# A change to a kernel

A Trainium2 kernel in raw Bass. Each change is traced through the code before it is run; then its result is given, and at the end why.

## The inputs

From the reference program:

~~~python
kernel_name = 'mk_vit_tower_d1_tok_img768_r4_f3a22c'
~~~

The reference program's inputs, by name, type and shape:

~~~text
x: float32 [8, 3, 96, 96]
L0_tok_w: float32 [192, 3, 8, 8]
L0_tok_b: float32 [192]
L0_attn_W_in: float32 [192, 902]
L0_attn_conv_w: float32 [512, 4]
L0_attn_conv_b: float32 [512]
L0_attn_dt_bias: float32 [6]
L0_attn_A_log: float32 [6]
L0_attn_D: float32 [6]
L0_attn_norm_w: float32 [384]
L0_attn_W_out: float32 [384, 192]
L0_ffn_ln1_w: float32 [192]
L0_ffn_ln1_b: float32 [192]
L0_ffn_ln2_w: float32 [192]
L0_ffn_ln2_b: float32 [192]
L0_ffn_attn_qkv_w: float32 [192, 576]
L0_ffn_attn_qkv_b: float32 [576]
L0_ffn_attn_proj_w: float32 [192, 192]
L0_ffn_attn_proj_b: float32 [192]
L0_ffn_w_g: float32 [192, 8]
L0_ffn_exp_fc_w: float32 [8, 192, 768]
L0_ffn_exp_fc_b: float32 [8, 1, 768]
L0_ffn_exp_proj_w: float32 [8, 768, 192]
L0_ffn_exp_proj_b: float32 [8, 1, 192]
~~~

## The kernel

This version passes the check below. Parts that the changes do not touch are left out, as marked.

~~~python
from contextlib import ExitStack
import concourse.bass as bass
from concourse import mybir
ALU = mybir.AluOpType
ACT = mybir.ActivationFunctionType
F32 = mybir.dt.float32
BF16 = mybir.dt.bfloat16
I32 = mybir.dt.int32
AX = mybir.AxisListType
IMAGES = 8
CHANNELS, SIDE, PATCH = 3, 96, 8
GRID = SIDE // PATCH
TOKENS = GRID * GRID
T = TOKENS // 2
TILES = 2 * IMAGES
D = 192
HALF = D // 2
NTOK = IMAGES * TOKENS
D_INNER = 2 * D
HEADS, HEAD = 6, 64
STATE = 64
NCH = (D_INNER + 2 * STATE) // 128
TAPS = 4
D_PROJ = 2 * D_INNER + 2 * STATE + HEADS
AHEADS, AHEAD = 12, 16
PAD = 32
GROUPS = AHEADS // 4
EXPERTS = 8
CAP = 360
CHUNK = CAP // 3
FF = 4 * D
FT = FF // 128
ROW = D + EXPERTS + 1
GATE0, TOKCOL = D, D + EXPERTS
SLOTS = EXPERTS * CAP
OUT_OF_RANGE = 8192.0
EPS = 1e-5
QMAX = 127.0
MAGIC = 12582912.0
assert CAP == int(2 * 1.25 * NTOK // EXPERTS) and CAP % 2 == 0 and NTOK == TILES * T
def tower(nc, a, out):
    with ExitStack() as ctx:
        def sb(name, shape, dt=F32):
            return ctx.enter_context(nc.sbuf_tensor(name, shape, dt))
        def over(arena, at, shape, dt=F32):
            names = "abcdef"[:len(shape) - 1]
            size = 1
            for n in shape[1:]:
                size *= n
            end = at + (size if dt == F32 else size // 2)
            view = arena[0:shape[0], at:end]
            if dt != F32:
                view = view.bitcast(dt)
            return view.rearrange(f"p ({' '.join(names)}) -> p {' '.join(names)}", **dict(zip(names, shape[1:]))), end
        def sem(name):
            return ctx.enter_context(nc.semaphore(name))
        xslots = nc.dram_tensor("xslots", [SLOTS, ROW], F32, kind="Internal").ap()
        ysum = nc.dram_tensor("ysum", [NTOK + CAP, D], F32, kind="Internal").ap()
        ps = ctx.enter_context(nc.psum_tensor("ps", [128, 8, 512], F32))
# ... lines 60 to 62 left out
        probs, n = over(arena_p, 0, [T, GROUPS, 4, 3, T])
        probsT, _ = over(arena_p, n, [T, GROUPS, 4, 3, T])
# ... lines 65 to 77 left out
        xd, _ = over(arena_q, 0, [T, TILES, ROW])
        ident = sb("ident", [128, 128])
        identb = sb("identb", [128, 128], BF16)
        r_le_t = sb("r_le_t", [T, T], BF16)
        r_gt_s = sb("r_gt_s", [T, T], BF16)
        r_lt_t = sb("r_lt_t", [T, T], BF16)
        onesb = sb("onesb", [T, T], BF16)
        onecol = sb("onecol", [128, 1])
        sumrow = sb("sumrow", [128, 128])
        causal = sb("causal", [T, 3, T])
        maskneg = sb("maskneg", [T, 3, T], BF16)
        minus_half = sb("minus_half", [T, TILES])
        revw = sb("revw", [T, TILES, EXPERTS])
        restart = sb("restart", [T, EXPERTS * 2 * TILES])
        win = sb("win", [HALF, 2, D_PROJ])
# ... lines 93 to 106 left out
        vb = sb("vb", [T, D])
# ... lines 108 to 153 left out
        yg = sb("yg", [128, 3, TOKENS])
        ysq = sb("ysq", [128, 3, TOKENS])
        msq = sb("msq", [T, 2])
        rms = sb("rms", [T, 2])
        xh = sb("xh", [T, 2, 2, D])
        xT = sb("xT", [HALF, 2, TOKENS])
        qs = sb("qs", [128, GROUPS, TOKENS])
        ks = sb("ks", [128, GROUPS, TOKENS])
        vaug = sb("vaug", [T, 2, AHEADS, PAD])
        smax = sb("smax", [T, 3, 4, 2])
        rden = sb("rden", [128, GROUPS, TOKENS])
        pvs = yg
        att = ysq
        x1 = sb("x1", [T, 2, D])
        xh2 = sb("xh2", [T, 2, D])
        x2 = sb("x2", [T, 2, D])
        x2T = sb("x2T", [HALF, 2, TOKENS])
        base = sb("base", [T, 2, D])
        lg = sb("lg", [T, TILES, EXPERTS])
        top = sb("top", [T, 2, TILES])
# ... lines 174 to 180 left out
        before = sb("before", [T, EXPERTS, 2 * TILES])
# ... lines 182 to 193 left out
        fill = sb("fill", [CHUNK, 3, ROW])
# ... lines 195 to 261 left out
        s_xT = sem("s_xT")
        s_q1 = sem("s_q1")
        s_k1 = sem("s_k1")
        s_q2 = sem("s_q2")
        s_k2 = sem("s_k2")
        s_v = sem("s_v")
        s_vaug = sem("s_vaug")
        s_s = sem("s_s")
        s_sub = sem("s_sub")
        s_exp = sem("s_exp")
        s_pT = sem("s_pT")
        s_pTe = sem("s_pTe")
        s_pv = sem("s_pv")
        s_ao = sem("s_ao")
        s_pvs = sem("s_pvs")
        s_sel = sem("s_sel")
        s_pr = sem("s_pr")
        s_x1 = sem("s_x1")
        s_base = sem("s_base")
        s_based = sem("s_based")
        s_var2 = sem("s_var2")
        s_rstd2 = sem("s_rstd2")
# ... lines 284 to 287 left out
        s_lgp = sem("s_lgp")
        s_lg = sem("s_lg")
        s_ln_step = sem("s_ln_step")
        s_max_step = sem("s_max_step")
        s_x1_step = sem("s_x1_step")
        s_ao_step = sem("s_ao_step")
        s_hot = sem("s_hot")
        s_pre = sem("s_pre")
        s_slot = sem("s_slot")
        s_pd = sem("s_pd")
        s_pe = sem("s_pe")
        s_gate = sem("s_gate")
        s_r_step = sem("s_r_step")
# ... lines 301 to 317 left out
        s_ex = [sem("s_ex0"), sem("s_ex1")]
        def bc(ap, n):
            return ap.unsqueeze(len(ap.shape)).to_broadcast(list(ap.shape) + [n])
        def bc_at(ap, at, n):
            v = ap.unsqueeze(at)
            s = list(v.shape)
            s[at] = n
            return v.to_broadcast(s)
        def imgs(t, i):
            return t[:, bass.ds(i * 2, 2), :]
        def tile(t, i, j):
            return t[:, bass.ds(i * 2 + j, 1), :].rearrange("t o d -> t (o d)")
        def run_slots(eng, slot):
            slot(0, 0, True, False)
            with eng.Fori(1, IMAGES - 2, 2) as i:
                slot(i, 1, False, False)
                slot(i + 1, 0, False, False)
            slot(7, 1, False, True)
        class Chain:
            def __init__(self, eng, s, i, per):
                self.eng, self.s, self.i, self.per, self.n = eng, s, i, per, 0
            def __call__(self, ins):
                self.n += 1
                ins.then_inc(self.s, 1)
                self.eng.wait_ge(self.s, self.i * self.per + self.n)
            def close(self):
                assert self.n == self.per, (self.n, self.per)
        block = ctx.enter_context(nc.Block())
        NPAR, NPART = 6, 14
        @block.sync
        def _(sp):
            def load(dst, src, s):
                sp.dma_start(dst, src).then_inc(s, 16)
# ... lines 351 to 372 left out
            def load_weights(e, p):
                load(fcw[:, p, :, :], a["L0_ffn_exp_fc_w"][e].rearrange("(c p) f -> p c f", p=HALF), s_ew[p])
                load(pjw[:, p, :, :], a["L0_ffn_exp_proj_w"][e].rearrange("(f p) d -> p f d", p=128), s_ew[p])
# ... lines 376 to 386 left out
            def load_rows(e, p):
                load(xs[:, p, :, :], xslots[bass.ds(e * CAP, CAP), :].rearrange("(c p) n -> p c n", p=CHUNK), s_ex[p])
# ... lines 389 to 404 left out
        def _(act):
            def load(dst, src, s):
                act.dma_start(dst, src).then_inc(s, 16)
            act_f = nc.scalar.activation
            for c in range(2):
                load(xin[:, c, NTOK // 2:], a["patches"][c * HALF:(c + 1) * HALF, NTOK // 2:], s_x)
            load(win_tok[:], a["patch_w"].rearrange("(c p) d -> p c d", p=HALF), s_w)
            for dst, name in ((tokb, "L0_tok_b"), (dtb, "L0_attn_dt_bias"), (alog, "L0_attn_A_log"),
                              (ln2w, "L0_ffn_ln2_w"), (ln2b, "L0_ffn_ln2_b"), (projb, "L0_ffn_attn_proj_b")):
                load(dst[:], a[name].rearrange("(o d) -> o d", o=1).to_broadcast(list(dst.shape)), s_w)
            act.wait_ge(s_w, 16 * 7)
            act_f(aexp[:], alog[:], ACT.Exp).then_inc(s_aexp, 1)
            act.wait_ge(s_rnd, 1)
            act_f(wqT[:].rearrange("p c k -> p (c k)"), rndw[:], ACT.Copy, bias=-MAGIC)
            act_f(xqT[:].rearrange("p c t -> p (c t)"), rnd, ACT.Copy, bias=-MAGIC).then_inc(s_q, 1)
            for b in range(IMAGES):
                act.wait_ge(s_hnT, b + 1)
                act_f(hnT[:, :, b * TOKENS:(b + 1) * TOKENS],
                      ps[0:HALF, b % 2, 0:2 * TOKENS].rearrange("k (c t) -> k c t", c=2), ACT.Copy).then_inc(s_hnTe, 1)
            act.wait_ge(s_dtT, 1)
            act_f(dtT[:].rearrange("h (n t) -> h n t", n=3), ps[0:HEADS, 2:5, 0:NTOK // 3], ACT.Copy).then_inc(s_dtTe, 1)
            act.wait_ge(s_dabs, 1)
            act_f(dexp[:], dabs[:], ACT.Exp, scale=-1.0).then_inc(s_dexp, 1)
            act.wait_ge(s_donep, 1)
            act_f(dlog[:], donep[:], ACT.Ln).then_inc(s_dlog, 1)
            def square(m):
                act.wait_ge(s_yg, m + 1)
                act_f(ysq[:], yg[:], ACT.Square).then_inc(s_ysq, 1)
            def ssm_slot(i, p, first, last):
                act.wait_ge(s_proj, i * 3 + 2)
                act.wait_ge(s_conv, i)
                act_f(xpad[:, 0:3, TAPS - 1:], ps[:, 1, 0:3 * TOKENS].rearrange("k (c t) -> k c t", c=3), ACT.Copy)
                act_f(xpad[:, 3, TAPS - 1:], ps[:, 2, 0:TOKENS], ACT.Copy).then_inc(s_xpad, 1)
                act.wait_ge(s_seg, i + 1)
                act.wait_ge(s_mix, i)
                act_f(decay[:].rearrange("s k h t -> s k (h t)"), ps[0:T, 5:8, 0:HEADS * T], ACT.Exp).then_inc(s_decay, 1)
                if not first:
                    square(i - 1)
                act.wait_ge(s_proj, i * 3 + 3)
                act_f(sz[:, p, :, :].rearrange("k c t -> k (c t)"), ps[:, 0, 0:3 * TOKENS], ACT.Silu).then_inc(s_z, 1)
                act.wait_ge(s_conv, i + 1)
                act_f(xc[:, p, :, :], conv[:], ACT.Silu).then_inc(s_xc, 1)
            run_slots(act, ssm_slot)
            square(IMAGES - 1)
            act.wait_ge(s_part, 16 * NPART)
            def enter_T(m):
                act.wait_ge(s_xhT, m + 1)
                for c in range(2):
                    ins = act_f(xT[:, c, :], ps[0:HALF, 4, c * TOKENS:(c + 1) * TOKENS], ACT.Identity,
                                bias=ln1b[:, c:c + 1], scale=ln1w[:, c:c + 1])
                ins.then_inc(s_xT, 1)
            def weighted(m):
                act.wait_ge(s_pv, m + 1)
                act_f(pvs[:].rearrange("p c t -> p (c t)"), ps[:, 7, 0:GROUPS * TOKENS], ACT.Copy).then_inc(s_pvs, 1)
            def att_x2(m):
                act.wait_ge(s_x2T, m + 1)
                act_f(x2T[:], ps[0:HALF, 4, 0:2 * TOKENS].rearrange("k (c t) -> k c t", c=2), ACT.Copy).then_inc(s_x2Te, 1)
            def logits(m):
                act.wait_ge(s_lgp, m + 1)
                act_f(imgs(lg, m), ps[0:T, 4, 0:2 * EXPERTS].rearrange("t (j e) -> t j e", j=2), ACT.Copy).then_inc(s_lg, 1)
            def att_slot(i, p, first, last):
                if not first:
                    weighted(i - 1)
                act.wait_ge(s_q1, i + 1)
                for c in range(GROUPS):
                    ins = act_f(qs[:, c, :], ps[:, 5, c * TOKENS:(c + 1) * TOKENS], ACT.Identity, bias=qkb[:, 0, c:c + 1])
                ins.then_inc(s_q2, 1)
                for r in range(3):
                    act.wait_ge(s_sub, i * 3 + (r + 1))
                    act_f(probs[:, r], probs[:, r], ACT.Exp).then_inc(s_exp, 1)
                    act.wait_ge(s_pT, i * 3 + (r + 1))
                    act_f(probsT[:, r].rearrange("s (b g) k t -> s b (g k t)", b=2),
                          ps[0:T, 5:7, 0:6 * T], ACT.Copy).then_inc(s_pTe, 1)
                    if r == 1 and not last:
                        enter_T(i + 1)
                if not first:
                    att_x2(i - 1)
                    logits(i - 1)
            enter_T(0)
            run_slots(act, att_slot)
            weighted(IMAGES - 1)
            att_x2(IMAGES - 1)
            logits(IMAGES - 1)
            act.wait_ge(s_pd, 1)
            act_f(pexp[:], pdiff[:], ACT.Exp).then_inc(s_pe, 1)
            def exp_slot(e, p, first, last):
                for f in range(FT):
                    if f == 0:
                        act.wait_ge(s_pj, e)
                    act.wait_ge(s_fc, e * FT + (f + 1))
                    act_f(hid[:, f, :], ps[:, 2 + (2 * p + f) % 4, 0:CAP], ACT.Gelu,
                          bias=fcb[:, bass.ds(e * FT + f, 1)]).then_inc(s_gelu, 1)
            run_slots(act, exp_slot)
        @block.gpsimd
        def _(pool):
# ... lines 500 to 507 left out
            g.memset(restart[:], 1.0)
            g.memset(fill[:], 0.0)
            g.memset(onesb[:], 1.0)
            g.memset(onecol[:], 1.0)
            g.memset(minus_half[:], -0.5)
            g.memset(xpad[:, :, 0:TAPS - 1], 0.0)
            g.memset(vaug[:], 1.0)
            g.memset(wqk[:], 0.0)
            g.memset(projw[:], 0.0)
            g.memset(sumrow[:], 0.0)
            g.memset(qkb[:], 0.0).then_inc(s_padb, 1)
            pool.wait_ge(s_padb, 1)
            for m in (ident, identb):
                g.affine_select(out=m[:], in_=m[:], compare_op=ALU.not_equal, fill=1.0, base=0,
                                pattern=[[-1, 128]], channel_multiplier=1)
            g.affine_select(out=sumrow[:], in_=sumrow[:], compare_op=ALU.not_equal, fill=1.0, base=-AHEAD,
                            pattern=[[-PAD, 4], [0, PAD]], channel_multiplier=1)
            g.affine_select(out=r_le_t[:], in_=r_le_t[:], compare_op=ALU.is_ge, fill=0.0, base=0,
                            pattern=[[1, T]], channel_multiplier=-1)
            g.affine_select(out=r_gt_s[:], in_=r_gt_s[:], compare_op=ALU.is_gt, fill=0.0, base=0,
                            pattern=[[-1, T]], channel_multiplier=1)
            g.affine_select(out=r_lt_t[:], in_=r_lt_t[:], compare_op=ALU.is_gt, fill=0.0, base=0,
                            pattern=[[1, T]], channel_multiplier=-1)
            g.affine_select(out=causal[:, 0:3:2, :], in_=causal[:, 0:3:2, :], compare_op=ALU.is_ge, fill=0.0,
                            base=0, pattern=[[0, 2], [1, T]], channel_multiplier=-1)
            g.affine_select(out=maskneg[:, 0:3:2, :], in_=maskneg[:, 0:3:2, :], compare_op=ALU.is_ge, fill=-1e30,
# ... lines 534 to 553 left out
            for k in range(2):
                for c in range(2):
                    src = wqkv[:, c, k * D:(k + 1) * D].rearrange("p (h d) -> p h d", d=AHEAD)
                    g.tensor_scalar(wqk[:, c, k, :, 0:AHEAD], src, 1.0 if k else scale, None, ALU.mult)
            g.tensor_scalar(qkb[:, 0, :], qkb[:, 0, :], scale, None, ALU.mult).then_inc(s_prep, 1)
            def pow_rms(m):
                pool.wait_ge(s_msq, m + 1)
                g.tensor_tensor(rms[:], msq[:], minus_half[:, 0:2], ALU.pow).then_inc(s_rms, 1)
            pool.wait_ge(s_as, 1)
            def ssm_slot(i, p, first, last):
                pool.wait_ge(s_seg, i)
                for k in range(3):
                    ins = g.tensor_tensor(amask[:, k], bc_at(bc_at(r_le_t[:], 1, HEADS), 1, 2),
                                          bc(asplit[:, k, bass.ds(i * 2, 2), :], T), ALU.mult)
                ins.then_inc(s_amask, 1)
                if not first:
                    pow_rms(i - 1)
            run_slots(pool, ssm_slot)
            pow_rms(IMAGES - 1)
            def rstd_ln(i):
                for n in range(2):
                    pool.wait_ge(s_var1, i * 2 + (n + 1))
                    g.tensor_tensor(rstd[:], veps[:], minus_half[:, 0:2], ALU.pow).then_inc(s_rstd1, 1)
            def after_attention(m):
                pool.wait_ge(s_x1, m + 1)
                pool.wait_ge(s_based, (m + 1) * 16)
                g.tensor_tensor(base[:], x1[:], imgs(h, m), ALU.add).then_inc(s_base, 1)
                pool.wait_ge(s_var2, m + 1)
                g.tensor_tensor(rstd[:], veps[:], minus_half[:, 0:2], ALU.pow).then_inc(s_rstd2, 1)
                pool.wait_ge(s_x2, m + 1)
                g.tensor_copy(xd[:, bass.ds(m * 2, 2), 0:D], x2[:]).then_inc(s_xd, 1)
            rstd_ln(0)
            g.iota(xd[:, :, TOKCOL].bitcast(I32), pattern=[[T, TILES]], base=0, channel_multiplier=1).then_inc(s_tokcol, 1)
            def att_slot(i, p, first, last):
                if not last:
                    rstd_ln(i + 1)
                if not first:
                    after_attention(i - 1)
            run_slots(pool, att_slot)
            after_attention(IMAGES - 1)
            pool.wait_ge(s_gate, 1)
            pool.wait_ge(s_slot, 1)
            pool.wait_ge(s_xd, IMAGES)
            pool.wait_ge(s_tokcol, 1)
# ... lines 598 to 603 left out
            pool.wait_ge(s_based, 16 * (IMAGES + 1))
            def exp_slot(e, p, first, last):
                pool.wait_ge(s_relay, e)
                pool.wait_ge(s_og, e + 1)
                pool.wait_ge(s_add, e * 48)
                g.tensor_tensor(sparep[:], onecol[0:1, :], onecol[0:1, :], ALU.mult).then_inc(s_relay, 1)
                for c in range(3):
                    g.indirect_dma_start(out=ysum[:, :],
                                         out_offset=bass.IndirectOffsetOnAxis(
                                             ap=xs[:, p, c, TOKCOL:TOKCOL + 1].bitcast(I32), axis=0),
                                         in_=og[:, p, c, :], in_offset=None, compute_op=ALU.add).then_inc(s_add, 16)
            run_slots(pool, exp_slot)
        @block.vector
        def _(dve):
            v = nc.vector
            dve.wait_ge(s_x, 16 * 4)
            v.tensor_reduce(absmax[0:HALF, 0:1], xin.rearrange("x c t -> x (c t)"), AX.X, ALU.max,
                            apply_absolute_value=True).then_inc(s_absmax, 1)
            dve.wait_ge(s_w, 16 * 7)
            v.tensor_reduce(absmax[0:HALF, 1:2], win_tok[:].rearrange("p j k -> p (j k)"), AX.X, ALU.max,
                            apply_absolute_value=True).then_inc(s_absmax, 1)
            dve.wait_ge(s_absall, 1)
            link = Chain(dve, s_a0, 0, 99)
# ... lines 627 to 653 left out
            for j in range(TILES):
                v.tensor_scalar(hn[:, j, :], h[:, j, :], mv_all[:, j, 0:1], rstd_all[:, j:j + 1],
                                ALU.subtract, ALU.mult).then_inc(s_hn, 1)
            dve.wait_ge(s_dtp, 1)
            link(v.tensor_tensor(dpre[:], ps[0:T, 5, 0:TILES * HEADS].rearrange("t (j h) -> t j h", h=HEADS),
# ... lines 659 to 680 left out
            def gate_y(m, q):
                step = Chain(dve, s_y_step, m, 1)
                dve.wait_ge(s_y, m + 1)
                for c in range(3):
                    ins = v.scalar_tensor_tensor(out=yg[:, c, :], in0=xc[:, q, c, :], scalar=dskip[:, c:c + 1],
                                                 in1=ps[:, 3, c * TOKENS:(c + 1) * TOKENS], op0=ALU.mult, op1=ALU.add)
                step(ins)
                v.tensor_tensor(yg[:], yg[:], sz[:, q], ALU.mult).then_inc(s_yg, 1)
            def residual(m):
                dve.wait_ge(s_wo, m + 1)
                v.tensor_scalar(msq[:], ps[0:T, 4, 400:402], 1.0 / D_INNER, EPS, ALU.mult, ALU.add).then_inc(s_msq, 1)
                dve.wait_ge(s_rms, m + 1)
                for j in range(2):
                    ins = v.scalar_tensor_tensor(out=tile(h, m, j), in0=ps[0:T, 4, j * D:(j + 1) * D],
                                                 scalar=rms[:, j:j + 1], in1=tile(h, m, j), op0=ALU.mult, op1=ALU.add)
                ins.then_inc(s_h1, 1)
            def ssm_slot(i, p, first, last):
                step = Chain(dve, s_conv_step, i, TAPS - 1)
                dve.wait_ge(s_xpad, i + 1)
# ... lines 700 to 725 left out
                dve.wait_ge(s_decay, i + 1)
                v.tensor_tensor(mix[:, p], decay[:], bc_at(cbm[:], 2, HEADS), ALU.mult).then_inc(s_mix, 1)
            run_slots(dve, ssm_slot)
            gate_y(IMAGES - 1, 1)
            residual(IMAGES - 1)
            def spread(step, src, s_var_):
                v.memset(spare[:], 0.0)
                v.bn_stats(stats[:, 0, :], src(0))
                step(v.bn_stats(stats[:, 1, :], src(1)))
                v.memset(spare[:], 0.0)
                v.bn_aggr(mv[:, 0, :], stats[:, 0, :])
                step(v.bn_aggr(mv[:, 1, :], stats[:, 1, :]))
                v.tensor_scalar_add(veps[:], mv[:, :, 1], EPS).then_inc(s_var_, 1)
            def normalise(src, dst, s_rstd_, count):
                dve.wait_ge(s_rstd_, count)
                for j in range(2):
                    ins = v.tensor_scalar(dst(j), src(j), mv[:, j, 0:1], rstd[:, j:j + 1], ALU.subtract, ALU.mult)
                return ins
            def enter(i, p):
                step = Chain(dve, s_ln_step, i, 5)
                spread(step, lambda j: tile(h, i, j), s_var1)
                step(normalise(lambda j: tile(h, i, j), lambda j: tile(u, i, j), s_rstd1, i * 2 + 1))
                spread(step, lambda j: tile(u, i, j), s_var1)
                normalise(lambda j: tile(u, i, j), lambda j: xh[:, p, j, :], s_rstd1, i * 2 + 2).then_inc(s_xh, 1)
                step.close()
            def softmax_shift(step, i, r):
                dve.wait_ge(s_s, i * 3 + (r + 1))
                if r < 2:
                    sc = ps[0:T, 2 * r:2 * r + 2, 0:6 * T].rearrange("t b (c s) -> t b c s", c=2)
                    own, both = sc[:, :, :, 0:T], sc[:, :, :, T:3 * T]
                    top4 = smax[:, r].rearrange("t (b c) j -> t b c j", b=2)
                    to = probs[:, r].rearrange("t (b c) k s -> t b c (k s)", b=2)
                else:
                    own, both, top4 = ps[0:T, 0:4, 0:T], ps[0:T, 0:4, T:3 * T], smax[:, r]
                    to = probs[:, r].rearrange("t g k s -> t g (k s)")
                v.tensor_reduce(top4[..., 0], own, AX.X, ALU.max)
                step(v.tensor_reduce(top4[..., 1], both, AX.X, ALU.max))
                v.tensor_tensor(to[..., 0:T], own, bc(top4[..., 0], T), ALU.subtract)
                v.tensor_tensor(to[..., T:3 * T], both, bc(top4[..., 1], 2 * T), ALU.subtract).then_inc(s_sub, 1)
            def attended(m):
                step = Chain(dve, s_ao_step, m, 1)
                dve.wait_ge(s_sel, m + 1)
                step(v.reciprocal(rden[:].rearrange("p c t -> p (c t)"), ps[:, 4, 0:GROUPS * TOKENS]))
                v.tensor_tensor(att[:], pvs[:], rden[:], ALU.mult).then_inc(s_ao, 1)
            def after_attention(m, between=None):
                step = Chain(dve, s_x1_step, m, 5)
                dve.wait_ge(s_pr, m + 1)
                step(v.tensor_tensor(x1[:], ps[0:T, 4, 0:2 * D].rearrange("t (j d) -> t j d", j=2),
                                     bc_at(projb[:], 1, 2), ALU.add))
                v.tensor_tensor(x1[:], x1[:], imgs(u, m), ALU.add).then_inc(s_x1, 1)
                dve.wait_ge(s_x1, m + 1)
                spread(step, lambda j: x1[:, j, :], s_var2)
                if between:
                    between()
                step(normalise(lambda j: x1[:, j, :], lambda j: xh2[:, j, :], s_rstd2, m + 1))
                step(v.tensor_tensor(xh2[:], xh2[:], bc_at(ln2w[:], 1, 2), ALU.mult))
                v.tensor_tensor(x2[:], xh2[:], bc_at(ln2b[:], 1, 2), ALU.add).then_inc(s_x2, 1)
                step.close()
            def att_slot(i, p, first, last):
                if not last:
                    enter(i + 1, 1 - p)
                dve.wait_ge(s_k1, i + 1)
                v.tensor_tensor(ks[:], ps[:, 6, 0:GROUPS * TOKENS].rearrange("p (c t) -> p c t", c=GROUPS),
                                bc(qkb[:, 1, :], TOKENS), ALU.add).then_inc(s_k2, 1)
                dve.wait_ge(s_v, i + 1)
                v.tensor_tensor(vaug[:, :, :, 0:AHEAD],
                                ps[0:T, 7, 0:2 * D].rearrange("t (j h d) -> t j h d", j=2, d=AHEAD),
                                bc_at(vb[:], 1, 2).rearrange("t j (h d) -> t j h d", d=AHEAD), ALU.add).then_inc(s_vaug, 1)
                if not first:
                    attended(i - 1)
                step = Chain(dve, s_max_step, i, 3)
                softmax_shift(step, i, 0)
                softmax_shift(step, i, 1)
                if first:
                    softmax_shift(step, i, 2)
                else:
                    after_attention(i - 1, lambda: softmax_shift(step, i, 2))
                step.close()
            dve.wait_ge(s_prep, 1)
            dve.wait_ge(s_part, 16 * NPART)
            dve.wait_ge(s_h1, IMAGES)
            enter(0, 0)
            run_slots(dve, att_slot)
            attended(IMAGES - 1)
            after_attention(IMAGES - 1)
            link = Chain(dve, s_r_step, 0, 99)
            dve.wait_ge(s_lg, IMAGES)
            src = lg
            for k in range(2):
# ... lines 815 to 819 left out
                if k == 0:
                    link(v.scalar_tensor_tensor(out=lg2[:], in0=hotb[:, 0], scalar=-3e38, in1=lg[:],
                                                op0=ALU.mult, op1=ALU.add))
                    src = lg2
            v.tensor_tensor(pdiff[:], top[:, 1, :], top[:, 0, :], ALU.subtract).then_inc(s_pd, 1)
            dve.wait_ge(s_pre, 1)
            prev = ps[0:T, 0, 0:2 * TILES * EXPERTS].rearrange("t (n e) -> t e n", e=EXPERTS)
# ... lines 827 to 846 left out
            link(v.tensor_tensor(g2[:], hotb[:, 1], bc(p2[:], EXPERTS), ALU.mult))
            v.tensor_tensor(xd[:, :, GATE0:GATE0 + EXPERTS], g1[:], g2[:], ALU.add).then_inc(s_gate, 1)
            def rows_out(e, p):
                dve.wait_ge(s_et, e + 1)
                for c in range(2):
                    ins = v.tensor_copy(xsT[:, p, c, :], ps[0:HALF, c, 0:CAP])
                ins.then_inc(s_ete, 1)
            rows_out(0, 0)
            dve.wait_ge(s_moeb, 16)
            def exp_slot(e, p, first, last):
                if not last:
                    rows_out(e + 1, 1 - p)
# ... lines 859 to 861 left out
                v.tensor_tensor(ob[:, 0:2, :], ps[0:CHUNK, 6, 0:2 * D].rearrange("s (c d) -> s c d", c=2),
                                bc_at(bias, 1, 2), ALU.add)
                v.tensor_tensor(ob[:, 2, :], ps[0:CHUNK, 7, 0:D], bias, ALU.add).then_inc(s_ob, 1)
                dve.wait_ge(s_ob, e + 1)
                dve.wait_ge(s_relay, e)
# ... lines 867 to 871 left out
        def _(pe):
# ... lines 873 to 906 left out
            def scan_out(m, q):
# ... lines 908 to 924 left out
                ins.then_inc(s_wo, 1)
            def ssm_slot(i, p, first, last):
                pe.wait_ge(s_dtx, i)
                pe.wait_ge(s_cbm, i)
                def project(bank, n, c0):
                    for c in range(n):
                        w = (c0 + c) * 128
                        for k in range(2):
                            ins = mm(ps[:, bank, c * TOKENS:(c + 1) * TOKENS], win[:, k, w:w + 128],
                                     hnT[:, k, bass.ds(i * TOKENS, TOKENS)], start=k == 0, stop=k == 1)
                    ins.then_inc(s_proj, 1)
# ... lines 936 to 959 left out
                mm(ps[0:T, 2, TOKENS:2 * TOKENS], xc[0:STATE, p, 3, 0:T], cT[:, :], start=True, stop=True)
                mm(ps[0:T, 2, 2 * TOKENS:2 * TOKENS + T], xc[0:STATE, p, 3, T:TOKENS], cT[:, T:TOKENS],
                   start=True, stop=True).then_inc(s_cb, 1)
            run_slots(pe, ssm_slot)
            scan_out(IMAGES - 1, 1)
            pe.wait_ge(s_prep, 1)
            pe.wait_ge(s_part, 16 * NPART)
            pe.wait_ge(s_h1, IMAGES)
            def weight_sums(m):
                pe.wait_ge(s_pvs, m + 1)
                mm(ps[:, 4, 0:GROUPS * TOKENS], sumrow[:], pvs[:].rearrange("p c t -> p (c t)"), start=True, stop=True
                   ).then_inc(s_sel, 1)
            def att_project(m):
                pe.wait_ge(s_ao, m + 1)
                for j in range(2):
                    for c in range(GROUPS):
                        ins = mm(ps[0:T, 4, j * D:(j + 1) * D], att[:, c, j * T:(j + 1) * T], projw[:, c, :],
                                 start=c == 0, stop=c == GROUPS - 1)
                ins.then_inc(s_pr, 1)
            def enter_T(m, p):
                pe.wait_ge(s_xh, m + 1)
                for c in range(2):
                    for j in range(2):
                        at = c * TOKENS + j * T
                        ins = tr(ps[0:HALF, 4, at:at + T], xh[:, p, j, c * HALF:(c + 1) * HALF], ident[0:T, 0:T])
                ins.then_inc(s_xhT, 1)
            def router_T(m):
                pe.wait_ge(s_x2, m + 1)
                for c in range(2):
                    for j in range(2):
                        at = c * TOKENS + j * T
                        ins = tr(ps[0:HALF, 4, at:at + T], x2[:, j, c * HALF:(c + 1) * HALF], ident[0:T, 0:T])
                ins.then_inc(s_x2T, 1)
            def router(m):
                pe.wait_ge(s_x2Te, m + 1)
                for j in range(2):
                    for c in range(2):
                        ins = mm(ps[0:T, 4, j * EXPERTS:(j + 1) * EXPERTS], x2T[:, c, j * T:(j + 1) * T], wg[:, c, :],
                                 start=c == 0, stop=c == 1)
                ins.then_inc(s_lgp, 1)
            rounds = [[(2 * r + n // 2, n % 2) for n in range(4)] for r in range(2)] + [[(n, 2) for n in range(4)]]
            def att_slot(i, p, first, last):
# ... lines 1002 to 1004 left out
                for k in range(2):
                    for c in range(GROUPS):
                        for f in range(2):
                            w = wqk[:, f, k, 4 * c:4 * c + 4, :].rearrange("p h d -> p (h d)")
                            ins = mm(ps[:, 5 + k, c * TOKENS:(c + 1) * TOKENS], w, xT[:, f, :], start=f == 0, stop=f == 1)
                    ins.then_inc(s_k1 if k else s_q1, 1)
                if not first:
                    pe.wait_ge(s_pvs, i)
                for j in range(2):
                    for f in range(2):
                        ins = mm(ps[0:T, 7, j * D:(j + 1) * D], xT[:, f, j * T:(j + 1) * T], wqkv[:, f, 2 * D:3 * D],
                                 start=f == 0, stop=f == 1)
                ins.then_inc(s_v, 1)
                if not first:
                    weight_sums(i - 1)
                def scores(r):
                    heads = 2 if r < 2 else 1
                    for bank in sorted({g for g, c in rounds[r]}):
                        mm(ps[0:T, bank, 0:heads * 3 * T].rearrange("t (c s) -> t c s", c=heads), identb[0:T, 0:T],
                           bc_at(maskneg[:].rearrange("t k s -> t (k s)"), 1, heads), start=True, stop=False)
                    for g, c in rounds[r]:
                        quad = slice(PAD * g, PAD * g + PAD)
                        at = c * 3 * T if r < 2 else 0
                        mm(ps[0:T, g, at:at + T], qs[quad, c, 0:T], ks[quad, c, 0:T], start=False, stop=False)
                        ins = mm(ps[0:T, g, at + T:at + 3 * T], qs[quad, c, T:TOKENS], ks[quad, c, :],
                                 start=False, stop=heads == 1 or c == 1)
                    ins.then_inc(s_s, 1)
                def turn(r):
                    pe.wait_ge(s_exp, i * 3 + (r + 1))
                    if r:
                        pe.wait_ge(s_pTe, i * 3 + r)
                    for n in range(4):
                        for k in range(3):
                            at = ((n % 2) * 3 + k) * T
                            ins = tr(ps[0:T, 5 + n // 2, at:at + T], probs[:, r, n, k, :], ident[0:T, 0:T])
                    ins.then_inc(s_pT, 1)
                def weigh(r):
                    pe.wait_ge(s_pTe, i * 3 + (r + 1))
                    for g, c in sorted(rounds[r], key=lambda head: head[1]):
                        n = rounds[r].index((g, c))
                        quad = slice(PAD * g, PAD * g + PAD)
                        at = c * TOKENS
                        mm(ps[quad, 7, at:at + TOKENS], vaug[:, 0, 4 * c + g, :],
                           probsT[:, r, n, 0:2, :].rearrange("s k t -> s (k t)"), start=True, stop=False)
                        ins = mm(ps[quad, 7, at + T:at + TOKENS], vaug[:, 1, 4 * c + g, :], probsT[:, r, n, 2, :],
                                 start=False, stop=True)
                    if r == 2:
                        ins.then_inc(s_pv, 1)
                pe.wait_ge(s_q2, i + 1)
                pe.wait_ge(s_k2, i + 1)
                scores(0)
                scores(1)
                if not first:
                    att_project(i - 1)
                turn(0)
                pe.wait_ge(s_sub, i * 3 + 2)
                scores(2)
                pe.wait_ge(s_vaug, i + 1)
                weigh(0)
                turn(1)
                if not first:
                    pe.wait_ge(s_x1, i)
                if not last:
                    enter_T(i + 1, 1 - p)
                weigh(1)
                turn(2)
                if not last:
                    pe.wait_ge(s_xT, i + 2)
                if not first:
                    router_T(i - 1)
                weigh(2)
                if not first:
                    router(i - 1)
            enter_T(0, 0)
            run_slots(pe, att_slot)
            weight_sums(IMAGES - 1)
            att_project(IMAGES - 1)
            pe.wait_ge(s_x1, IMAGES)
            router_T(IMAGES - 1)
            router(IMAGES - 1)
            pe.wait_ge(s_pd, 1)
            hot = hotb[:].rearrange("t k j e -> t (k j e)")
            mm(ps[0:T, 0, 0:2 * TILES * EXPERTS], r_lt_t[:], hot, start=True, stop=True)
            mm(ps[0:T, 1, 0:2 * TILES * EXPERTS], onesb[:], hot, start=True, stop=True).then_inc(s_pre, 1)
            def rows_in(e, p, n):
                pe.wait_ge(s_ex[p], n * 16)
                for c in range(2):
                    for k in range(3):
                        ins = tr(ps[0:HALF, c, k * CHUNK:(k + 1) * CHUNK], xs[:, p, k, c * HALF:(c + 1) * HALF],
                                 ident[0:CHUNK, 0:CHUNK])
                ins.then_inc(s_et, 1)
            pe.wait_ge(s_slot, 1)
            rows_in(0, 0, 1)
            def exp_slot(e, p, first, last):
                half = 1 if first else 4 if last else None
                n = half if half else (e + (1 if p else 2)) // 2
# ... lines 1101 to 1133 left out
_INS = ["x", "L0_tok_w", "L0_tok_b", "L0_attn_W_in", "L0_attn_conv_w", "L0_attn_conv_b", "L0_attn_dt_bias",
# ... lines 1135 to 1138 left out
_OUTS = [((IMAGES, TOKENS, D), "float32")]
def kernel(**inputs):
# ... lines 1141 to 1146 left out
    for name, x in _layouts({n: inputs[n] for n in _INS}).items():
        x = _np.ascontiguousarray(x)
        arrays[f"in_{name}_dram"] = x
        aps[name] = nc.dram_tensor(f"in_{name}_dram", x.shape, _mybir.dt.from_np(x.dtype), kind="ExternalInput").ap()
    shape, dtype = _OUTS[0]
    out = nc.dram_tensor("out_0_dram", shape, _mybir.dt.from_np(_np.dtype(dtype)), kind="ExternalOutput").ap()
# ... lines 1153 to 1156 left out
~~~

## The check

Each version is built for the chip and then run in the instruction-level simulator with its race detector on. The run must end, and the outputs must be finite and agree with the reference within bounds. A version can fail by a data race, a semaphore race, a deadlock, NaN or inf, wrong values, a read of memory that it has not written, or a refusal by the build. The simulator fills memory that was never written with NaN and refuses most reads of bytes that still belong to an earlier tile.

## Change 1, to the kernel above

~~~diff
--- before.py
+++ after.py
@@ -83,7 +83,6 @@
         r_lt_t = sb("r_lt_t", [T, T], BF16)
         onesb = sb("onesb", [T, T], BF16)
         onecol = sb("onecol", [128, 1])
-        sumrow = sb("sumrow", [128, 128])
         causal = sb("causal", [T, 3, T])
         maskneg = sb("maskneg", [T, 3, T], BF16)
         minus_half = sb("minus_half", [T, TILES])
@@ -159,10 +158,12 @@
         xT = sb("xT", [HALF, 2, TOKENS])
         qs = sb("qs", [128, GROUPS, TOKENS])
         ks = sb("ks", [128, GROUPS, TOKENS])
-        vaug = sb("vaug", [T, 2, AHEADS, PAD])
+        vpad = sb("vpad", [T, 2, AHEADS, PAD])
         smax = sb("smax", [T, 3, 4, 2])
-        rden = sb("rden", [128, GROUPS, TOKENS])
-        pvs = yg
+        sneg = sb("sneg", [T, 3, 4, 2])
+        psums = sb("psums", [T, 3, 4, 2])
+        rden = sb("rden", [T, 3, 4, 2])
+        rdenb = yg
         att = ysq
         x1 = sb("x1", [T, 2, D])
         xh2 = sb("xh2", [T, 2, D])
@@ -265,16 +266,18 @@
         s_q2 = sem("s_q2")
         s_k2 = sem("s_k2")
         s_v = sem("s_v")
-        s_vaug = sem("s_vaug")
+        s_vpad = sem("s_vpad")
         s_s = sem("s_s")
-        s_sub = sem("s_sub")
+        s_max = sem("s_max")
         s_exp = sem("s_exp")
         s_pT = sem("s_pT")
         s_pTe = sem("s_pTe")
         s_pv = sem("s_pv")
         s_ao = sem("s_ao")
-        s_pvs = sem("s_pvs")
-        s_sel = sem("s_sel")
+        s_psum = sem("s_psum")
+        s_rden = sem("s_rden")
+        s_rdenp = sem("s_rdenp")
+        s_rdenb = sem("s_rdenb")
         s_pr = sem("s_pr")
         s_x1 = sem("s_x1")
         s_base = sem("s_base")
@@ -291,6 +294,7 @@
         s_max_step = sem("s_max_step")
         s_x1_step = sem("s_x1_step")
         s_ao_step = sem("s_ao_step")
+        s_rden_step = sem("s_rden_step")
         s_hot = sem("s_hot")
         s_pre = sem("s_pre")
         s_slot = sem("s_slot")
@@ -453,9 +457,9 @@
                     ins = act_f(xT[:, c, :], ps[0:HALF, 4, c * TOKENS:(c + 1) * TOKENS], ACT.Identity,
                                 bias=ln1b[:, c:c + 1], scale=ln1w[:, c:c + 1])
                 ins.then_inc(s_xT, 1)
-            def weighted(m):
-                act.wait_ge(s_pv, m + 1)
-                act_f(pvs[:].rearrange("p c t -> p (c t)"), ps[:, 7, 0:GROUPS * TOKENS], ACT.Copy).then_inc(s_pvs, 1)
+            def spread_inverses(m):
+                act.wait_ge(s_rdenp, m + 1)
+                act_f(rdenb[:].rearrange("p c t -> p (c t)"), ps[:, 0, 0:GROUPS * TOKENS], ACT.Copy).then_inc(s_rdenb, 1)
             def att_x2(m):
                 act.wait_ge(s_x2T, m + 1)
                 act_f(x2T[:], ps[0:HALF, 4, 0:2 * TOKENS].rearrange("k (c t) -> k c t", c=2), ACT.Copy).then_inc(s_x2Te, 1)
@@ -463,26 +467,36 @@
                 act.wait_ge(s_lgp, m + 1)
                 act_f(imgs(lg, m), ps[0:T, 4, 0:2 * EXPERTS].rearrange("t (j e) -> t j e", j=2), ACT.Copy).then_inc(s_lg, 1)
             def att_slot(i, p, first, last):
-                if not first:
-                    weighted(i - 1)
                 act.wait_ge(s_q1, i + 1)
                 for c in range(GROUPS):
                     ins = act_f(qs[:, c, :], ps[:, 5, c * TOKENS:(c + 1) * TOKENS], ACT.Identity, bias=qkb[:, 0, c:c + 1])
                 ins.then_inc(s_q2, 1)
-                for r in range(3):
-                    act.wait_ge(s_sub, i * 3 + (r + 1))
-                    act_f(probs[:, r], probs[:, r], ACT.Exp).then_inc(s_exp, 1)
+                def weights(r):
+                    act.wait_ge(s_max, i * 3 + (r + 1))
+                    for n in range(4):
+                        bank, at = (2 * r + n // 2, n % 2 * 3 * T) if r < 2 else (n, 0)
+                        act_f(probs[:, r, n, 0, :], ps[0:T, bank, at:at + T], ACT.Exp, bias=sneg[:, r, n, 0:1])
+                        ins = act_f(probs[:, r, n, 1:3, :].rearrange("t k s -> t (k s)"),
+                                    ps[0:T, bank, at + T:at + 3 * T], ACT.Exp, bias=sneg[:, r, n, 1:2])
+                    ins.then_inc(s_exp, 1)
+                def turned(r):
                     act.wait_ge(s_pT, i * 3 + (r + 1))
                     act_f(probsT[:, r].rearrange("s (b g) k t -> s b (g k t)", b=2),
                           ps[0:T, 5:7, 0:6 * T], ACT.Copy).then_inc(s_pTe, 1)
-                    if r == 1 and not last:
-                        enter_T(i + 1)
+                weights(0)
+                weights(1)
+                turned(0)
+                if not last:
+                    enter_T(i + 1)
+                turned(1)
+                weights(2)
+                turned(2)
+                spread_inverses(i)
                 if not first:
                     att_x2(i - 1)
                     logits(i - 1)
             enter_T(0)
             run_slots(act, att_slot)
-            weighted(IMAGES - 1)
             att_x2(IMAGES - 1)
             logits(IMAGES - 1)
             act.wait_ge(s_pd, 1)
@@ -511,17 +525,14 @@
             g.memset(onecol[:], 1.0)
             g.memset(minus_half[:], -0.5)
             g.memset(xpad[:, :, 0:TAPS - 1], 0.0)
-            g.memset(vaug[:], 1.0)
+            g.memset(vpad[:], 0.0)
             g.memset(wqk[:], 0.0)
             g.memset(projw[:], 0.0)
-            g.memset(sumrow[:], 0.0)
             g.memset(qkb[:], 0.0).then_inc(s_padb, 1)
             pool.wait_ge(s_padb, 1)
             for m in (ident, identb):
                 g.affine_select(out=m[:], in_=m[:], compare_op=ALU.not_equal, fill=1.0, base=0,
                                 pattern=[[-1, 128]], channel_multiplier=1)
-            g.affine_select(out=sumrow[:], in_=sumrow[:], compare_op=ALU.not_equal, fill=1.0, base=-AHEAD,
-                            pattern=[[-PAD, 4], [0, PAD]], channel_multiplier=1)
             g.affine_select(out=r_le_t[:], in_=r_le_t[:], compare_op=ALU.is_ge, fill=0.0, base=0,
                             pattern=[[1, T]], channel_multiplier=-1)
             g.affine_select(out=r_gt_s[:], in_=r_gt_s[:], compare_op=ALU.is_gt, fill=0.0, base=0,
@@ -585,10 +596,10 @@
             rstd_ln(0)
             g.iota(xd[:, :, TOKCOL].bitcast(I32), pattern=[[T, TILES]], base=0, channel_multiplier=1).then_inc(s_tokcol, 1)
             def att_slot(i, p, first, last):
+                if not first:
+                    after_attention(i - 1)
                 if not last:
                     rstd_ln(i + 1)
-                if not first:
-                    after_attention(i - 1)
             run_slots(pool, att_slot)
             after_attention(IMAGES - 1)
             pool.wait_ge(s_gate, 1)
@@ -748,25 +759,32 @@
                 spread(step, lambda j: tile(u, i, j), s_var1)
                 normalise(lambda j: tile(u, i, j), lambda j: xh[:, p, j, :], s_rstd1, i * 2 + 2).then_inc(s_xh, 1)
                 step.close()
-            def softmax_shift(step, i, r):
+            def maxima(i, r):
+                step = Chain(dve, s_max_step, i * 3 + r, 1)
                 dve.wait_ge(s_s, i * 3 + (r + 1))
                 if r < 2:
                     sc = ps[0:T, 2 * r:2 * r + 2, 0:6 * T].rearrange("t b (c s) -> t b c s", c=2)
                     own, both = sc[:, :, :, 0:T], sc[:, :, :, T:3 * T]
                     top4 = smax[:, r].rearrange("t (b c) j -> t b c j", b=2)
-                    to = probs[:, r].rearrange("t (b c) k s -> t b c (k s)", b=2)
                 else:
                     own, both, top4 = ps[0:T, 0:4, 0:T], ps[0:T, 0:4, T:3 * T], smax[:, r]
-                    to = probs[:, r].rearrange("t g k s -> t g (k s)")
                 v.tensor_reduce(top4[..., 0], own, AX.X, ALU.max)
                 step(v.tensor_reduce(top4[..., 1], both, AX.X, ALU.max))
-                v.tensor_tensor(to[..., 0:T], own, bc(top4[..., 0], T), ALU.subtract)
-                v.tensor_tensor(to[..., T:3 * T], both, bc(top4[..., 1], 2 * T), ALU.subtract).then_inc(s_sub, 1)
+                v.tensor_scalar(sneg[:, r], smax[:, r], -1.0, None, ALU.mult).then_inc(s_max, 1)
+            def weight_sums(i, r):
+                dve.wait_ge(s_exp, i * 3 + (r + 1))
+                v.tensor_reduce(psums[:, r, :, 0], probs[:, r, :, 0, :], AX.X, ALU.add)
+                return v.tensor_reduce(psums[:, r, :, 1], probs[:, r, :, 1:3, :].rearrange("t g k s -> t g (k s)"),
+                                       AX.X, ALU.add)
+            def inverses(i):
+                step = Chain(dve, s_rden_step, i, 1)
+                step(weight_sums(i, 2))
+                v.reciprocal(rden[:], psums[:]).then_inc(s_rden, 1)
             def attended(m):
-                step = Chain(dve, s_ao_step, m, 1)
-                dve.wait_ge(s_sel, m + 1)
-                step(v.reciprocal(rden[:].rearrange("p c t -> p (c t)"), ps[:, 4, 0:GROUPS * TOKENS]))
-                v.tensor_tensor(att[:], pvs[:], rden[:], ALU.mult).then_inc(s_ao, 1)
+                dve.wait_ge(s_pv, m + 1)
+                dve.wait_ge(s_rdenb, m + 1)
+                v.tensor_tensor(att[:].rearrange("p c t -> p (c t)"), ps[:, 7, 0:GROUPS * TOKENS],
+                                rdenb[:].rearrange("p c t -> p (c t)"), ALU.mult).then_inc(s_ao, 1)
             def after_attention(m, between=None):
                 step = Chain(dve, s_x1_step, m, 5)
                 dve.wait_ge(s_pr, m + 1)
@@ -784,23 +802,26 @@
             def att_slot(i, p, first, last):
                 if not last:
                     enter(i + 1, 1 - p)
+                if not first:
+                    attended(i - 1)
                 dve.wait_ge(s_k1, i + 1)
                 v.tensor_tensor(ks[:], ps[:, 6, 0:GROUPS * TOKENS].rearrange("p (c t) -> p c t", c=GROUPS),
                                 bc(qkb[:, 1, :], TOKENS), ALU.add).then_inc(s_k2, 1)
                 dve.wait_ge(s_v, i + 1)
-                v.tensor_tensor(vaug[:, :, :, 0:AHEAD],
+                v.tensor_tensor(vpad[:, :, :, 0:AHEAD],
                                 ps[0:T, 7, 0:2 * D].rearrange("t (j h d) -> t j h d", j=2, d=AHEAD),
-                                bc_at(vb[:], 1, 2).rearrange("t j (h d) -> t j h d", d=AHEAD), ALU.add).then_inc(s_vaug, 1)
-                if not first:
-                    attended(i - 1)
-                step = Chain(dve, s_max_step, i, 3)
-                softmax_shift(step, i, 0)
-                softmax_shift(step, i, 1)
+                                bc_at(vb[:], 1, 2).rearrange("t j (h d) -> t j h d", d=AHEAD), ALU.add).then_inc(s_vpad, 1)
+                maxima(i, 0)
+                maxima(i, 1)
+                def third():
+                    weight_sums(i, 0)
+                    weight_sums(i, 1)
+                    maxima(i, 2)
                 if first:
-                    softmax_shift(step, i, 2)
+                    third()
                 else:
-                    after_attention(i - 1, lambda: softmax_shift(step, i, 2))
-                step.close()
+                    after_attention(i - 1, third)
+                inverses(i)
             dve.wait_ge(s_prep, 1)
             dve.wait_ge(s_part, 16 * NPART)
             dve.wait_ge(s_h1, IMAGES)
@@ -965,10 +986,6 @@
             pe.wait_ge(s_prep, 1)
             pe.wait_ge(s_part, 16 * NPART)
             pe.wait_ge(s_h1, IMAGES)
-            def weight_sums(m):
-                pe.wait_ge(s_pvs, m + 1)
-                mm(ps[:, 4, 0:GROUPS * TOKENS], sumrow[:], pvs[:].rearrange("p c t -> p (c t)"), start=True, stop=True
-                   ).then_inc(s_sel, 1)
             def att_project(m):
                 pe.wait_ge(s_ao, m + 1)
                 for j in range(2):
@@ -1009,14 +1026,12 @@
                             ins = mm(ps[:, 5 + k, c * TOKENS:(c + 1) * TOKENS], w, xT[:, f, :], start=f == 0, stop=f == 1)
                     ins.then_inc(s_k1 if k else s_q1, 1)
                 if not first:
-                    pe.wait_ge(s_pvs, i)
+                    pe.wait_ge(s_ao, i)
                 for j in range(2):
                     for f in range(2):
                         ins = mm(ps[0:T, 7, j * D:(j + 1) * D], xT[:, f, j * T:(j + 1) * T], wqkv[:, f, 2 * D:3 * D],
                                  start=f == 0, stop=f == 1)
                 ins.then_inc(s_v, 1)
-                if not first:
-                    weight_sums(i - 1)
                 def scores(r):
                     heads = 2 if r < 2 else 1
                     for bank in sorted({g for g, c in rounds[r]}):
@@ -1044,9 +1059,9 @@
                         n = rounds[r].index((g, c))
                         quad = slice(PAD * g, PAD * g + PAD)
                         at = c * TOKENS
-                        mm(ps[quad, 7, at:at + TOKENS], vaug[:, 0, 4 * c + g, :],
+                        mm(ps[quad, 7, at:at + TOKENS], vpad[:, 0, 4 * c + g, :],
                            probsT[:, r, n, 0:2, :].rearrange("s k t -> s (k t)"), start=True, stop=False)
-                        ins = mm(ps[quad, 7, at + T:at + TOKENS], vaug[:, 1, 4 * c + g, :], probsT[:, r, n, 2, :],
+                        ins = mm(ps[quad, 7, at + T:at + TOKENS], vpad[:, 1, 4 * c + g, :], probsT[:, r, n, 2, :],
                                  start=False, stop=True)
                     if r == 2:
                         ins.then_inc(s_pv, 1)
@@ -1057,27 +1072,36 @@
                 if not first:
                     att_project(i - 1)
                 turn(0)
-                pe.wait_ge(s_sub, i * 3 + 2)
-                scores(2)
-                pe.wait_ge(s_vaug, i + 1)
-                weigh(0)
-                turn(1)
                 if not first:
                     pe.wait_ge(s_x1, i)
                 if not last:
                     enter_T(i + 1, 1 - p)
+                pe.wait_ge(s_exp, i * 3 + 2)
+                scores(2)
+                pe.wait_ge(s_vpad, i + 1)
+                weigh(0)
+                turn(1)
+                if not last:
+                    pe.wait_ge(s_xT, i + 2)
+                if not first:
+                    router_T(i - 1)
                 weigh(1)
                 turn(2)
-                if not last:
-                    pe.wait_ge(s_xT, i + 2)
-                if not first:
-                    router_T(i - 1)
+                if not first:
+                    router(i - 1)
+                pe.wait_ge(s_rden, i + 1)
+                for c in range(GROUPS):
+                    for j in range(2):
+                        at = c * TOKENS + j * T
+                        for g in range(4):
+                            r, n = (g // 2, g % 2 * 2 + c) if c < 2 else (2, g)
+                            ins = mm(ps[PAD * g:PAD * g + PAD, 0, at:at + T],
+                                     rden[:, r, n, j:j + 1].to_broadcast([T, PAD]), ident[0:T, 0:T],
+                                     start=True, stop=True)
+                ins.then_inc(s_rdenp, 1)
                 weigh(2)
-                if not first:
-                    router(i - 1)
             enter_T(0, 0)
             run_slots(pe, att_slot)
-            weight_sums(IMAGES - 1)
             att_project(IMAGES - 1)
             pe.wait_ge(s_x1, IMAGES)
             router_T(IMAGES - 1)
~~~

### Trace

1. The diff, hunk by hunk.
- `sumrow` is removed; `vaug` becomes `vpad`. `rden` shrinks to [T,3,4,2], `sneg` and `psums` are new, and `rdenb = yg` replaces `pvs`.
- Semaphores: `s_vaug` becomes `s_vpad` and `s_sub` becomes `s_max`. `s_pvs` and `s_sel` go. `s_psum`, `s_rden`, `s_rdenp`, `s_rdenb` and `s_rden_step` come.
- ACT: `weighted` becomes `spread_inverses` (bank 0 to `rdenb`). Exp now reads PSUM banks 0-3 with bias `sneg`, in the order weights 0, weights 1, turned 0, `enter_T`, turned 1, weights 2, turned 2.
- Pool: `vpad` is zeroed, the `sumrow` set-up goes, and in `att_slot` `after_attention(i - 1)` now precedes `rstd_ln(i + 1)`.
- DVE: `maxima`, `weight_sums` and `inverses` are new. `attended` reads bank 7 and moves up, behind `enter(i + 1)`.
- PE: the sum matmul on bank 4 goes and the V projection waits on `s_ao`. `enter_T`, `router_T` and `router` move up, and 24 broadcast matmuls write bank 0.

2. Space and names. `sumrow` frees 512 B per partition and `rden` falls from 1728 B to 96 B; `sneg` and `psums` add 96 B each. The total shrinks. Printed uses of the old names are all replaced; lines 534 to 553 and parts of PE `att_slot` are left out and cannot be judged.

3. Is the new matmul legal? The stationary operand `rden[:, r, n, j:j+1].to_broadcast([T, PAD])` is fp32 in SBUF, with T=72 partitions in dim 0 and step 0 over 32 columns. The moving operand is `ident[0:T, 0:T]`. The output is 32 partitions starting at 0/32/64/96, 72 columns wide. Total columns are 3*144=432, inside one bank. The result is rden[t] on each of 32 rows. For c<2, head (g,c) has r=g//2 and n=2*(g%2)+c, which matches `rounds`; for c=2, r=2 and n=g. Shape and index agree.

4. Slot 0, PSUM banks 0-3. `scores(0)` fills banks 0,1 and `scores(1)` banks 2,3. DVE `maxima(0,0)` reads banks 0,1 and then gives `s_max`=1; only after that does ACT `weights(0)` read banks 0,1. The same holds for round 1 on banks 2,3. Can `scores(2)` overwrite live scores? It waits `s_exp >= 2`, which follows both ACT reads, themselves behind both DVE reads. That closes it.

5. Slot 0, bank 0 again. PE waits `s_rden >= 1`. `inverses(0)` gives it after `weight_sums(0,2)` waited `s_exp >= 3`, so DVE and ACT have both finished with banks 0-3. ACT reads bank 0 after `s_rdenp`. `rdenb` is `yg`, whose scan-phase reads ended before `s_h1` reached IMAGES. The `psums` parts are written in DVE order and `step(weight_sums(i, 2))` waits before the reciprocal. No fault here.

6. Slot 0, banks 4, 5, 6, 7.
- `turn(0)` writes 5,6 after `s_q2` and `s_k2`; `turn(1)` waits `s_pTe >= 1` and `turn(2)` waits `s_pTe >= 2`.
- `weigh(0)` writes bank 7 behind `s_vpad`=1, after DVE read V.
- `enter_T(1)` writes bank 4 once `s_xh`=2. ACT empties it between turned 0 and turned 1, and PE waits `s_xT >= 2` only after `turn(1)`, which needs turned 0 alone. No cycle.

7. Chains in slot 0. `maxima` uses base i*3+r with one step each: targets 1, 2, 3 for i=0 and 4, 5, 6 for i=1, against one increment per call. `s_rden_step` targets i+1. `after_attention` still counts 1+2+1+1=5. All consistent.

8. Pool's new order. Does Pool's `after_attention(i - 1)` depend on something DVE does only after `rstd_ln(i + 1)`? First trip, i=0: Pool skips `after_attention` and runs `rstd_ln(1)`, giving `s_rstd1` 3 and 4 as DVE's `enter(1, 1)` supplies `s_var1` 3 and 4. Slot 0 completes.

9. Middle trip, i=1. Pool's first instruction is `pool.wait_ge(s_x1, m + 1)` with m=0, so `s_x1 >= 1`. The only increment of `s_x1` is DVE's `v.tensor_tensor(x1[:], x1[:], imgs(u, m), ALU.add).then_inc(s_x1, 1)` in `after_attention(0, third)`, which DVE runs late in its slot 1. Its value is still 0.

10. DVE slot 1 begins with `enter(i + 1, 1 - p)`, that is `enter(2, 0)`. `spread` raises `s_var1` to 5. Then `normalise(..., s_rstd1, i * 2 + 1)` waits for `s_rstd1 >= 5`. The only increments of `s_rstd1` come from Pool's `rstd_ln`: 2 from `rstd_ln(0)` and 2 from `rstd_ln(1)`, so 4. The fifth lies in `rstd_ln(2)`, behind Pool's blocked `s_x1` wait. Each instruction stream runs its waits in program order, so neither passes the other.

11. Can another engine break the cycle? PE in slot 1 can issue Q and K, then waits `s_ao >= 1`; `s_ao` comes from `attended(0)`, which stands behind DVE's stuck `enter(2)`. ACT can make `qs` and then waits `s_max >= 4`, also DVE's. Neither adds to `s_x1` or `s_rstd1`. The old order ran `rstd_ln(2)` before the `s_x1` wait, which kept this open.

12. Could something fail earlier in slot 1? PE writes banks 5,6 for Q and K after `weigh(2)` of slot 0, which waited `s_pTe >= 3`, so ACT's last read is over. ACT rewrites `qs` after `s_q1`=2, behind slot 0's score matmuls on PE. `attended(0)` and the V projection never start. The last trip, i=7, has no `rstd_ln`, so it would not cycle, but it is never reached.

13. Weighing. Slot 0 and the new operands show no earlier fault. The cycle in slot 1 holds on every schedule: Pool waits for `s_x1`=1 from DVE, and DVE waits for `s_rstd1`=5 from Pool. The forecast is that the run stops there with all engines waiting.

Verdict before the run: it deadlocks (chance of passing: 2 in 100).

### Result

The version deadlocked.

~~~text
DeadlockException: Deadlock detected!
simulate(): machine quiescent with 29 timeline(s) still parked — deadlock:
  core 0 I-1574: parked on SemWait { wait: SyncWait { sync_type: semaphore, id: 161, ant_name: Some("s_rstd1"), wait_mode: sem_ge_reg, wait_value: None, wait_reg: Some("DVE_tmp_1552") }, receive_overhead_ns: 11 }
  core 0 I-2680: parked on SemWait { wait: SyncWait { sync_type: semaphore, id: 177, ant_name: Some("s_ao"), wait_mode: sem_ge_reg, wait_value: None, wait_reg: Some("PE_PE_run_slots_fori_2656_i_snap_2659") }, receive_overhead_ns: 29 }
  core 0 I-3470: parked on SemWait { wait: SyncWait { sync_type: semaphore, id: 184, ant_name: Some("s_base"), wait_mode: sem_ge_reg, wait_value: None, wait_reg: Some("SP_tmp_103") }, receive_overhead_ns: 0 }
  core 0 I-353: parked on SemWait { wait: SyncWait { sync_type: semaphore, id: 172, ant_name: Some("s_max"), wait_mode: sem_ge_reg, wait_value: None, wait_reg: Some("Activation_tmp_350") }, receive_overhead_ns: 8 }
[cut]
~~~

## Trying a fix

Steps 9 and 10 found it: DVE I-1574 parks on `s_rstd1`, behind Pool's swapped `att_slot`. The same slip sits in ACT: `spread_inverses(i)` needs `s_rdenp`, PE first runs `router(i - 1)`, which needs `s_x2Te` from the later `att_x2(i - 1)`. Both orders need mending.

~~~diff
--- before.py
+++ after.py
@@ -492,8 +492,8 @@
                 weights(2)
                 turned(2)
-                spread_inverses(i)
                 if not first:
                     att_x2(i - 1)
                     logits(i - 1)
+                spread_inverses(i)
             enter_T(0)
             run_slots(act, att_slot)
@@ -597,8 +597,8 @@
             g.iota(xd[:, :, TOKCOL].bitcast(I32), pattern=[[T, TILES]], base=0, channel_multiplier=1).then_inc(s_tokcol, 1)
             def att_slot(i, p, first, last):
-                if not first:
-                    after_attention(i - 1)
                 if not last:
                     rstd_ln(i + 1)
+                if not first:
+                    after_attention(i - 1)
             run_slots(pool, att_slot)
             after_attention(IMAGES - 1)
~~~

Pool now supplies `rstd_ln(i + 1)` before it needs `s_x1`, and ACT supplies `s_x2Te` before it needs `s_rdenp`. Bank 4 is also covered: `att_project(i)` follows `s_ao`, hence `s_rdenb`, hence `logits(i - 1)`. No count or space changes. The remaining risk is a fault from slot 1 on that never ran, or one in left-out lines; the printed waits there close when followed through. Chance of passing: 88 in 100.

The patched version passed the check.

The run confirms that with both hunks every slot completes and the outputs agree; the version was not run on a chip. It does not test either hunk alone. The patch cures both cycles. It gives up the change's new Pool order, and ACT now empties bank 0 only after `logits(i - 1)`. By the code, the second cycle could instead be mended on PE, by placing `router(i - 1)` after the broadcast matmuls. The `att_project(IMAGES - 1)` after the slots would then also need a wait on `s_lg`, because `s_rdenb` would no longer put it behind the read of bank 4 in `logits(6)` (not run).

## Why change 1 failed

The rule comes from the code: a wait whose only increment lies behind a wait that depends on it never ends. It decides both cycles, Pool against DVE and ACT against PE, so by the code either hunk alone would still hang in slot 1 (not run). Before the change, Pool ran `rstd_ln(i + 1)` first, and ACT's `att_slot` had no other wait between its last `probsT` copy and `att_x2(i - 1)`.

The Trainium skill's page Debugging Trainium Hangs names an unsatisfiable set of semaphore waits as a cause of hangs, so a chip would hang too.

The trace in hindsight. Steps 9 and 10 decided it, and both hold.

Step 12 is false in "so it would not cycle". The Pool cycle is absent at i=7, but PE's `router(6)` would wait for `s_x2Te` = 7 from `att_x2(6)`, behind ACT's `spread_inverses(7)`, which waits for `s_rdenp` = 8, given after `router(6)`.

The trace never tested that ACT order, so it missed the second deadlock, first met at i=1. The patched version does not have it. The lines left out, noted in step 2, did not bear on the verdict.

To carry over. When calls are reordered inside a software-pipelined slot, walk the first, a middle and the last slot on every engine and check that each wait's increment does not stand behind a wait that needs this one. After finding one cycle, check the other moved handshakes, here ACT's `spread_inverses` against PE's `router`.
